# Pacing of the Pool queue's edge scatters and attribute gathers in the first phase

A Trainium2 kernel in raw Bass, reviewed for correctness before it was run.

## The reference

~~~python
import numpy as np
import jax
import jax.numpy as jnp
def _softmax(x, axis=-1):
    return jax.nn.softmax(x, axis=axis)
def _gelu(x):
    return jax.nn.gelu(x, approximate=True)
def _silu(x):
    return jax.nn.silu(x)
def _sigmoid(x):
    return jax.nn.sigmoid(x)
def _layernorm(x, axis=-1, eps=1e-05):
    m = jnp.mean(x, axis=axis, keepdims=True)
    v = jnp.var(x, axis=axis, keepdims=True)
    return (x - m) / jnp.sqrt(v + eps)
def _scatter_add(tgt, idx, src, axis=0):
    return tgt.at[idx].add(src)
def _segment_sum(src, seg, n):
    return jax.ops.segment_sum(src, seg, n)
kernel_name = 'mk_gnn_preln_d4_gnn_r16_bba598'
def setup_inputs(seed: int=0):
    np.random.seed(seed)
    _w = jnp.asarray
    def _rec_inputs():
        import jax
        import jax.numpy as jnp
        _gk = jax.random.key(seed)
        x = -0.0005121 + 1.001 * jax.random.normal(jax.random.fold_in(_gk, 1), (6250, 64), jnp.float32)
        src = jax.random.randint(jax.random.fold_in(_gk, 2), (200000,), 0, 6250, jnp.int32)
        dst = jnp.minimum((6250 * jax.random.uniform(jax.random.fold_in(_gk, 3), (200000,)) ** 2.0).astype(jnp.int32), 99999)
        _o = jnp.argsort(dst, stable=True)
        src = src[_o]
        dst = dst[_o]
        edge_attr_32 = -5.16925e-05 + 1.00005 * jax.random.normal(jax.random.fold_in(_gk, 13), (200000, 32), jnp.float32)
        edge_type_4 = jax.random.randint(jax.random.fold_in(_gk, 15), (200000,), 0, 4, jnp.int32)
        return (x, src, dst, edge_attr_32, edge_type_4)
    x, src, dst, edge_attr_32, edge_type_4 = _rec_inputs()
    def _L0_gnn_setup():
        import jax, jax.numpy as jnp
        import numpy as np
        N = 3125
        E = 50000
        H = 64
        K = 4
        STEPS = 4
        def _gru_cell(a, feat, w_ih, w_hh, b_ih, b_hh):
            gi = a @ w_ih.T + b_ih
            gh = feat @ w_hh.T + b_hh
            i_r, i_z, i_n = jnp.split(gi, 3, axis=-1)
            h_r, h_z, h_n = jnp.split(gh, 3, axis=-1)
            r = jax.nn.sigmoid(i_r + h_r)
            z = jax.nn.sigmoid(i_z + h_z)
            n = jnp.tanh(i_n + r * h_n)
            return (1.0 - z) * n + z * feat
        key = jax.random.key(seed)
        ks = jax.random.split(key, 10)
        s = 0.05
        return {'h': jax.random.normal(ks[0], (N, H), jnp.float32), 'W': jax.random.normal(ks[1], (K, H, H), jnp.float32) * s, 'b': jax.random.normal(ks[2], (K, H), jnp.float32) * s, 'w_ih': jax.random.normal(ks[3], (3 * H, H), jnp.float32) * s, 'w_hh': jax.random.normal(ks[4], (3 * H, H), jnp.float32) * s, 'b_ih': jax.random.normal(ks[5], (3 * H,), jnp.float32) * s, 'b_hh': jax.random.normal(ks[6], (3 * H,), jnp.float32) * s, 'src': jax.random.randint(ks[7], (E,), 0, N, dtype=jnp.int32), 'dst': jax.random.randint(ks[8], (E,), 0, N, dtype=jnp.int32), 'etypes': jax.random.randint(ks[9], (E,), 0, K, dtype=jnp.int32)}
    _L0_gnn_all = _L0_gnn_setup()
    _L0_gnn_in = {k: v for k, v in _L0_gnn_all.items() if k in ('W', 'b', 'w_ih', 'w_hh', 'b_ih', 'b_hh')}
    del _L0_gnn_all
    def _L1_gnn_setup():
        import jax, jax.numpy as jnp
        import numpy as np
        N_NODES = 3125
        N_EDGES = 50000
        IN_DIM = 64
        OUT_DIM = 64
        ALPHA = 0.2
        key = jax.random.key(seed)
        k1, k2, k3, k4 = jax.random.split(key, 4)
        x = jax.random.normal(k1, (N_NODES, IN_DIM), dtype=jnp.float32)
        edge_index = jax.random.randint(k2, (2, N_EDGES), 0, N_NODES, dtype=jnp.int64)
        W = jax.random.normal(k3, (OUT_DIM, IN_DIM), dtype=jnp.float32) * (1.0 / np.sqrt(IN_DIM))
        a = jax.random.normal(k4, (1, 2 * OUT_DIM), dtype=jnp.float32) * (1.0 / np.sqrt(2 * OUT_DIM))
        return {'x': x, 'edge_index': edge_index, 'W': W, 'a': a}
    _L1_gnn_all = _L1_gnn_setup()
    _L1_gnn_in = {k: v for k, v in _L1_gnn_all.items() if k in ('W', 'a')}
    del _L1_gnn_all
    def _L2_gnn_setup():
        import jax, jax.numpy as jnp
        import numpy as np
        N_SRC = 6250
        N_DST = 6250
        N_EDGES = 62500
        D = 64
        key = jax.random.key(seed)
        k1, k2, k3 = jax.random.split(key, 3)
        src_emb = jax.random.normal(k1, (N_SRC, D), dtype=jnp.float32)
        edge_src = jax.random.randint(k2, (N_EDGES,), 0, N_SRC, dtype=jnp.int64)
        edge_dst = jax.random.randint(k3, (N_EDGES,), 0, N_DST, dtype=jnp.int64)
        return {'src_emb': src_emb, 'edge_src': edge_src, 'edge_dst': edge_dst, 'num_dst': N_DST}
    _L2_gnn_all = _L2_gnn_setup()
    _L2_gnn_in = {k: v for k, v in _L2_gnn_all.items() if k in ()}
    del _L2_gnn_all
    def _L3_gnn_setup():
        import jax, jax.numpy as jnp
        import numpy as np
        N_NODES = 6250
        N_EDGES = 200000
        EDGE_OUT = 32
        HID = 128
        NODE_OUT = 64
        N_GRAPHS = 16
        key = jax.random.key(seed)
        ks = jax.random.split(key, 9)
        x = jax.random.normal(ks[0], (N_NODES, 64), dtype=jnp.float32)
        edge_index = jax.random.randint(ks[1], (2, N_EDGES), 0, N_NODES, dtype=jnp.int64)
        edge_attr = jax.random.normal(ks[2], (N_EDGES, EDGE_OUT), dtype=jnp.float32)
        u = jax.random.normal(ks[3], (N_GRAPHS, 1), dtype=jnp.float32)
        batch = jnp.sort(jax.random.randint(ks[4], (N_NODES,), 0, N_GRAPHS, dtype=jnp.int64))
        d_in = 3 * EDGE_OUT + 1
        W1 = jax.random.normal(ks[5], (d_in, HID), dtype=jnp.float32) / np.sqrt(d_in)
        b1 = jnp.zeros((HID,), dtype=jnp.float32)
        W2 = jax.random.normal(ks[6], (HID, NODE_OUT), dtype=jnp.float32) / np.sqrt(HID)
        b2 = jnp.zeros((NODE_OUT,), dtype=jnp.float32)
        return {'x': x, 'edge_index': edge_index, 'edge_attr': edge_attr, 'u': u, 'batch': batch, 'W1': W1, 'b1': b1, 'W2': W2, 'b2': b2}
    _L3_gnn_all = _L3_gnn_setup()
    _L3_gnn_in = {k: v for k, v in _L3_gnn_all.items() if k in ('u', 'W1', 'b1', 'W2', 'b2')}
    del _L3_gnn_all
    return {'x': x, 'src': src, 'dst': dst, 'edge_attr_32': edge_attr_32, 'edge_type_4': edge_type_4, 'L0_gnn_W': _L0_gnn_in['W'], 'L0_gnn_b': _L0_gnn_in['b'], 'L0_gnn_w_ih': _L0_gnn_in['w_ih'], 'L0_gnn_w_hh': _L0_gnn_in['w_hh'], 'L0_gnn_b_ih': _L0_gnn_in['b_ih'], 'L0_gnn_b_hh': _L0_gnn_in['b_hh'], 'L1_gnn_W': _L1_gnn_in['W'], 'L1_gnn_a': _L1_gnn_in['a'], 'L3_gnn_u': _L3_gnn_in['u'], 'L3_gnn_W1': _L3_gnn_in['W1'], 'L3_gnn_b1': _L3_gnn_in['b1'], 'L3_gnn_W2': _L3_gnn_in['W2'], 'L3_gnn_b2': _L3_gnn_in['b2']}
def reference(x, src, dst, edge_attr_32, edge_type_4, L0_gnn_W, L0_gnn_b, L0_gnn_w_ih, L0_gnn_w_hh, L0_gnn_b_ih, L0_gnn_b_hh, L1_gnn_W, L1_gnn_a, L3_gnn_u, L3_gnn_W1, L3_gnn_b1, L3_gnn_W2, L3_gnn_b2):
    import jax
    import jax.numpy as jnp
    def _L0_gnn_ref(h, W, b, w_ih, w_hh, b_ih, b_hh, src, dst, etypes):
        import jax, jax.numpy as jnp
        import numpy as np
        N = 3125
        E = 50000
        H = 64
        K = 4
        STEPS = 4
        def _gru_cell(a, feat, w_ih, w_hh, b_ih, b_hh):
            gi = a @ w_ih.T + b_ih
            gh = feat @ w_hh.T + b_hh
            i_r, i_z, i_n = jnp.split(gi, 3, axis=-1)
            h_r, h_z, h_n = jnp.split(gh, 3, axis=-1)
            r = jax.nn.sigmoid(i_r + h_r)
            z = jax.nn.sigmoid(i_z + h_z)
            n = jnp.tanh(i_n + r * h_n)
            return (1.0 - z) * n + z * feat
        num_nodes = h.shape[0]
        def step(feat, _):
            transformed = jnp.einsum('nd,khd->knh', feat, W) + b[:, None, :]
            msgs = transformed[etypes, src]
            a = jax.ops.segment_sum(msgs, dst, num_segments=num_nodes)
            feat = _gru_cell(a, feat, w_ih, w_hh, b_ih, b_hh)
            return (feat, None)
        feat, _ = jax.lax.scan(step, h, None, length=STEPS)
        return feat
    def _L1_gnn_ref(x, edge_index, W, a):
        import jax, jax.numpy as jnp
        import numpy as np
        N_NODES = 3125
        N_EDGES = 50000
        IN_DIM = 64
        OUT_DIM = 64
        ALPHA = 0.2
        num_nodes = x.shape[0]
        h = x @ W.T
        src, dst = (edge_index[0], edge_index[1])
        a_src = a[0, :OUT_DIM]
        a_dst = a[0, OUT_DIM:]
        e = jax.nn.leaky_relu(h[src] @ a_src + h[dst] @ a_dst, ALPHA)
        seg_max = jax.ops.segment_max(e, src, num_segments=num_nodes)
        exp_e = jnp.exp(e - seg_max[src])
        denom = jax.ops.segment_sum(exp_e, src, num_segments=num_nodes)
        attention = exp_e / denom[src]
        h_prime = jax.ops.segment_sum(attention[:, None] * h[src], dst, num_segments=num_nodes)
        return jax.nn.elu(h_prime)
    def _L2_gnn_ref(src_emb, edge_src, edge_dst, num_dst):
        import jax, jax.numpy as jnp
        import numpy as np
        N_SRC = 6250
        N_DST = 6250
        N_EDGES = 62500
        D = 64
        messages = src_emb[edge_src]
        dst_emb = jax.ops.segment_sum(messages, edge_dst, num_segments=num_dst)
        return dst_emb
    def _L3_gnn_ref(x, edge_index, edge_attr, u, batch, W1, b1, W2, b2):
        import jax, jax.numpy as jnp
        import numpy as np
        N_NODES = 6250
        N_EDGES = 200000
        EDGE_OUT = 32
        HID = 128
        NODE_OUT = 64
        N_GRAPHS = 16
        N = x.shape[0]
        row = edge_index[0]
        seg_sum = jax.ops.segment_sum(edge_attr, row, num_segments=N)
        seg_max = jax.ops.segment_max(edge_attr, row, num_segments=N)
        cnt = jax.ops.segment_sum(jnp.ones((edge_attr.shape[0], 1), edge_attr.dtype), row, num_segments=N)
        seg_mean = seg_sum / jnp.maximum(cnt, 1.0)
        seg_max = jnp.where(cnt > 0, seg_max, 0.0)
        h = jnp.concatenate([seg_sum, seg_max, seg_mean, u[batch]], axis=1)
        h = jax.nn.relu(h @ W1 + b1)
        return h @ W2 + b2
    edge_index = jnp.stack([src, dst])
    batch0 = jnp.zeros((6250,), jnp.int32)
    h = jnp.maximum(_layernorm(x, axis=-1), 0.0)
    x = x + _L0_gnn_ref(h, L0_gnn_W, L0_gnn_b, L0_gnn_w_ih, L0_gnn_w_hh, L0_gnn_b_ih, L0_gnn_b_hh, src, dst, edge_type_4)
    h = jnp.maximum(_layernorm(x, axis=-1), 0.0)
    x = x + _L1_gnn_ref(h, edge_index, L1_gnn_W, L1_gnn_a)
    h = jnp.maximum(_layernorm(x, axis=-1), 0.0)
    x = x + _L2_gnn_ref(h, src, dst, 6250)
    h = jnp.maximum(_layernorm(x, axis=-1), 0.0)
    x = x + _L3_gnn_ref(h, edge_index, edge_attr_32, L3_gnn_u, batch0, L3_gnn_W1, L3_gnn_b1, L3_gnn_W2, L3_gnn_b2)
    return x
_drawn_inputs = setup_inputs
def setup_inputs(seed=0):
    import zlib
    import numpy as np
    out = dict(_drawn_inputs(seed))
    spreads = {'L3_gnn_b1': (0.0, 2.0), 'L3_gnn_b2': (0.0, 2.0)}
    factors = {'L0_gnn_b_hh': 2.818, 'L1_gnn_a': 6.761, 'L3_gnn_u': 30.158}
    for name, (base, spread) in spreads.items():
        noise = np.random.default_rng([zlib.crc32(name.encode()), seed]).standard_normal(out[name].shape)
        drawn = base * np.exp(spread * noise) if base else spread * noise
        out[name] = jnp.asarray(drawn.astype(out[name].dtype))
    for name, factor in factors.items():
        out[name] = (out[name] * factor).astype(out[name].dtype)
    return out
~~~

## The kernel before

This version passed the check below.

Parts that the change does not touch are left out, as marked.

~~~python
import concourse.bass as bass
from concourse import mybir
from contextlib import ExitStack
from itertools import count
F32 = mybir.dt.float32
BF16 = mybir.dt.bfloat16
F16 = mybir.dt.float16
F32R = mybir.dt.float32r
I32 = mybir.dt.int32
U16 = mybir.dt.uint16
U8 = mybir.dt.uint8
ALU = mybir.AluOpType
ACT = mybir.ActivationFunctionType
AX = mybir.AxisListType
P = 128
N = 6250
NB = 49
NP = NB * P
D = 64
FA = 32
KT = 4
STEPS = 4
E = 200000
EC = 1568
ET = P * EC
HID = 128
BIG = 3.4028234663852886e38
PAD = 1e38
LP, LC = 125, 1600
SW = 2048
NCOL = (E + P - 1) // P
GC = 16
NGC = (NCOL + GC - 1) // GC
COLS = KT * NP
CB = COLS // 512
SIZE_BITS = 18
TRASH = -(-NP * COLS >> SIZE_BITS) << SIZE_BITS
MARK = 1 << 29
ALL = TRASH + P * SW
LEVELS = 18
ROUNDS = 2 * (LEVELS - 11)
OFF = 1024
HQ = NP // 2
GW = 448
NG = HQ // GW
SEG = 256
NSG = SW // SEG
LIVE = -(-E // SW)
NX = -(-LIVE * NSG // P)
XR = NX * P
APART = 64
XALL = XR * NP + P * NSG * APART
UNIT = 2.0 ** 24
PPS = KT * NB + NX
SLAB = 49
NS = EC // SLAB
LATE = 45
EXTRA_GROUP = 42
EXTRA_BLOCK = 42
LOT = 7
NL = NB // LOT
HALF = 25 * P
SPEC = 24
FIRST = 25
LANES = 10
SPARSE, FEW, AFLOAT = 240, 1, 4
QW = 1568
NQ = NP // QW
assert NCOL % GC > AFLOAT and SPARSE % GC == 0
assert LP * LC == E and LC <= SW and COLS % 512 == 0 and NP * COLS <= TRASH and ALL < MARK
assert NS * SLAB == EC and HQ == NG * GW and NQ * QW == NP and SPEC * P + D == HQ and KT < NX <= 2 * KT
def pieces(c):
    return KT if c <= NB else NX - KT
def walk():
    return [*range(NB - 4), NB, NB + 1, *range(NB - 4, NB)]
def first_pieces():
    found, n = {}, 0
    for c in walk():
        found[c] = n
        n += pieces(c)
    return found
FIRST_OF = first_pieces()
def piece_no(c, k):
    return FIRST_OF[c] + k
def widened_by():
    found, done = [], {"act": 0, "dve": 0}
    for n in range(PPS):
        both = n >= FIRST_OF[NB - 1] or FIRST_OF[NB] <= n < FIRST_OF[NB] + NX
        who = "dve" if both and n % 2 == 0 else "act"
        done[who] += 1
        found.append((who, done[who]))
    return found
WIDENED = widened_by()
RAWS, WIDES, TBUFS, DIRECT = 4, 5, 4, 4
BLOCKS = 2 * NB
def half_pieces():
    found, units = [], []
    for st in range(1, STEPS):
        for h in range(2):
            lots = [("block", c, [k, k + 1]) for c in range(NB) for k in range(0, KT, 2)]
            lots += [("extra", 0, list(range(g, min(g + 2, NX)))) for g in range(0, NX, 2)]
            for kind, c, ks in lots:
                for at, k in enumerate(ks):
                    found.append((st, h, kind, c, k, len(units), at))
                units.append((st, h, kind, c, ks, len(found) - 1))
    return found, units
PIECES, HALF_LOADS = half_pieces()
MPS = len(PIECES) // (STEPS - 1)
HALF_AT = MPS // 2
LEAD = WIDES - 1
assert MPS == 2 * (NB * KT + NX)
def by_dve(m):
    return m % 5 in (1, 3)
def nth_widened(m):
    who = by_dve(m)
    return sum(by_dve(k) == who for k in range(m + 1))
def turn(st, q):
    return BLOCKS * (st - 1) + q
def used_up_to(t):
    st, q = divmod(t, BLOCKS)
    h, c = divmod(q, NB)
    return MPS * st + HALF_AT * h + KT * (c + 1)
def loads_of(t):
    return sum(k % BLOCKS >= DIRECT for k in range(t % TBUFS, t + 1, TBUFS))
def stores_of(st, p):
    per = (NB + 1 - p % 2) // 2
    return per * (st - 1) + p // 2 + 1
def products_at():
    found, p = {}, 2
    for c in range(NB):
        for k in ((0, 2) if c % 3 == 0 else (1,)):
            if p < NB:
                found[c, k] = p
                p += 1
    assert p == NB
    return found
PRODUCTS = products_at()
MADE = {KT * c + k + 1: p for (c, k), p in PRODUCTS.items()}
SENT = {0: (0,), 1: (1,)}
for at, p in MADE.items():
    SENT[at + 2] = SENT.get(at + 2, ()) + (p,)
EXTRA_TICK = HALF_AT - 8
LUMP = 4
LUMPS = 2 * FA // LUMP
SLABS = 3
SLAB_US, STEP_US, TICK_US, LATE_US = 78, 850, 1.97, 13
def slab_turns():
    scans, stores, free = {}, {}, 2
    for n in range(NS):
        st, rest = divmod(max(LATE_US + SLAB_US * n, 0), STEP_US)
        i = int(rest / TICK_US)
        first = max(MPS * st + i if i < MPS else MPS * (st + 1) + 2, free)
        for k in range(LUMPS):
            scans[first + 2 * k] = (n, k)
        free = first + 2 * LUMPS + 2
        stores[free - 1] = n
    return scans, stores
SCANS, STORES = slab_turns()
assert len(SCANS) == NS * LUMPS and max(STORES) < MPS * (STEPS - 1)
GATHERED = {(6, 0): 1, (16, 15): 2, (27, 0): 3}
def node_rows(tile, rows):
    full = NB - 1
    return ((tile[:, 0:FIRST, :], rows[0:FIRST * P, :].rearrange("(b p) f -> p b f", p=P)),
            (tile[:, FIRST:full, :], rows[FIRST * P:full * P, :].rearrange("(b p) f -> p b f", p=P)),
            (tile[0:N - full * P, full, :], rows[full * P:N, :]))
class Chain:
    def __init__(self, eng, sem):
        self.eng, self.sem, self.n = eng, sem, 0
    def __call__(self, ins):
        self.n += 1
        ins.then_inc(self.sem, 1)
        self.eng.wait_ge(self.sem, self.n)
def in_turn(js):
    body, tail = js[:-2], js[-2:]
    return [(h, j) for j in body for h in range(2)] + [(h, j) for h in range(2) for j in tail]
def handed_over():
    n, at, cur, found = 0, [0, 0], [0, 0], []
    def run(order):
        nonlocal n
        for h, _ in order:
            n += 1
            at[h], cur[h] = n, 1 - cur[h]
    def both():
        nonlocal n
        n += 1
        for h in range(2):
            at[h], cur[h] = n, 1 - cur[h]
    for k in range(1, 11):
        run([(h, j) for j in range(k) for h in range(2)])
    both()
    both()
    run(in_turn([9, 8, 7, 6, 5, 4, 3, 2, 1, 0]))
    for k in range(12, LEVELS + 1):
        found.append([(at[h], cur[h]) for h in range(2)])
        run([(h, j) for j in range(k - 11) for h in range(2)])
        both()
        run(in_turn([9, 8, 7]))
        found.append([(at[h], cur[h]) for h in range(2)])
        run(in_turn([6, 5, 4, 3, 2, 1, 0]))
    assert cur[0] == cur[1]
    return found, n, cur[0]
TURNS, COMPARED, LAST = handed_over()
def ahead_of(k):
    return FEW if k < SPARSE else AFLOAT
def scatters_on(k):
    return 16 * ((NCOL - 1 - k) // LANES + 1)
def build(nc, x, src, dst, attr, etype, W0, b0, wih, whh, bih, bhh, W1g, a1, u3, W13, b13, W23, b23, out):
    top = ExitStack()
    class Phase(ExitStack):
        stale = []
        def __init__(self):
            super().__init__()
            self.held = []
            self.callback(self.tidy)
        def tidy(self):
            nc.all_engine_barrier()
            for s in Phase.stale:
                nc.release_semaphore(s)
            Phase.stale = self.held
            for s in self.held:
                nc.gpsimd.sem_clear(s)
    def sems(st, *names):
        made_here = [nc.alloc_semaphore(n) for n in names]
        st.held += made_here
        return made_here
    def dma_sems(*names):
        return [nc.alloc_semaphore(n) for n in names]
    made = count()
    def sb(st, name, shape, dt=F32):
        return st.enter_context(nc.sbuf_tensor(f"{name}_{next(made)}", shape, dt))
    ps_all = top.enter_context(nc.psum_tensor("ps_all", [P, 8 * 512], F32))
    def bank(b, n=1):
        return ps_all[:, b * 512:(b + n) * 512]
    def along(ap, n):
        p, k = ap.shape
        return ap.rearrange("p (k a) -> p k a", a=1).broadcast_to((p, k, n))
    def across(ap, k):
        p, n = ap.shape
        return ap.rearrange("p (a n) -> p a n", a=1).broadcast_to((p, k, n))
    def norm_dve(dve, link, X, feat, tiles, s_var, s_dev):
        t3, m1, v1, sd = tiles
        link(dve.tensor_reduce(m1[:, :], X, AX.X, ALU.add))
        link(dve.tensor_scalar(m1[:, :], m1[:, :], 1.0 / D, None, ALU.mult))
        link(dve.tensor_tensor(feat, X, along(m1[:, :], D), ALU.subtract))
        link(dve.tensor_tensor(t3, feat, feat, ALU.mult))
        link(dve.tensor_reduce(v1[:, :], t3, AX.X, ALU.add))
        dve.tensor_scalar(v1[:, :], v1[:, :], 1.0 / D, 1e-5, ALU.mult, ALU.add).then_inc(s_var, 1)
        dve.wait_ge(s_dev, 1)
        link(dve.reciprocal(sd[:, :], sd[:, :]))
        link(dve.tensor_scalar(feat, feat, 0.0, None, ALU.max))
        link(dve.tensor_tensor(feat, feat, along(sd[:, :], D), ALU.mult))
    def norm_act(act, tiles, s_var, s_dev):
        act.wait_ge(s_var, 1)
        act.activation(tiles[3][:, :], tiles[2][:, :], ACT.Sqrt).then_inc(s_dev, 1)
    def norm_tiles(st, tag):
        t3 = sb(st, tag + "t3", [P, NB, D])
        return [t3[:, :, :]] + [sb(st, tag + n, [P, NB]) for n in ("m1", "v1", "sd")]
    with top:
        mat_d = nc.dram_tensor("mat_d", (ALL, 1), U8).ap()
        mat = mat_d[0:NP * COLS, :].rearrange("(r c) a -> r (c a)", c=COLS)
        ext_d = nc.dram_tensor("ext_d", (XALL, 1), U8).ap()
        ext = ext_d[0:XR * NP, :].rearrange("(r c) a -> r (c a)", c=NP)
        msg_d = nc.dram_tensor("msg_d", (NP * KT, D), F32).ap()
        two_d = nc.dram_tensor("two_d", (NP * KT, 2 * D), F32).ap()
        csum_d = nc.dram_tensor("csum_d", (NP * NP + P, 1), F32).ap()
        csum = csum_d[0:NP * NP, :].rearrange("(r c) a -> r (c a)", c=NP)
        edge_d = nc.dram_tensor("edge_d", (NP * NP + P, 1), U8).ap()
        edges = edge_d[0:NP * NP, :].rearrange("(r c) a -> r (c a)", c=NP)
        base_d = nc.dram_tensor("base_d", (NP, NP), F16).ap()
        F_d = nc.dram_tensor("F_d", (NP, D), F32).ap()
        key2_d = nc.dram_tensor("key2_d", (P * SW,), I32).ap()
        exF_d = nc.dram_tensor("exF_d", (3, NSG, P), F32).ap()
        exT_d = nc.dram_tensor("exT_d", (XR,), I32).ap()
        exC_d = nc.dram_tensor("exC_d", (XR,), F32).ap()
        seg_d = nc.dram_tensor("seg_d", (ET, 2 * FA), F32).ap()
        car_d = nc.dram_tensor("car_d", (P, 2 * FA), F32).ap()
        dot_d = nc.dram_tensor("dot_d", (NP,), F32).ap()
        dot3_d = nc.dram_tensor("dot3_d", (3, NP), BF16).ap()
        iota = sb(top, "iota", [P, P])
        ident = sb(top, "ident", [P, P])
        tri = sb(top, "tri", [P, P])
        ones = sb(top, "ones", [P, P])
        cn_src = sb(top, "cn_src", [P, NB])
        whole = sb(top, "whole", [P, 1])
        state = sb(top, "state", [P, 2 * FA])
        endI = sb(top, "endI", [P, NB], I32)
        rowI = sb(top, "rowI", [P, NB], I32)
        cross = sb(top, "cross", [P, NB])
        ex = {n: sb(top, "ex_" + n, [P, NSG]) for n in ("src", "dst", "type", "cnt")}
        X = sb(top, "X", [P, NB, D])
        two = sb(top, "two", [P, 2 * NP])
        G, R1 = two[:, 0:NP], two[:, NP:2 * NP]
        XI = R1[:, NB * D:NB * D + NB * D].rearrange("p (b f) -> p b f", f=D)
        hot = R1[:, 0:NSG * P].rearrange("p (j n) -> p j n", n=P)
        hotB = R1[:, NSG * P:NSG * (P + NB)].rearrange("p (j n) -> p j n", n=NB)
        with Phase() as ph:
# ... lines 297 to 335 left out
            TR = [sb(ph, f"TR{k}", [P, KT, 2 * D]) for k in range(TBUFS)]
# ... lines 337 to 340 left out
            srcK = sb(ph, "srcK", [P, EC + 1])
            t32 = sb(ph, "t32", [P, 3, KT * D])
            flat = X[:, :, :].rearrange("p b f -> p (b f)")
            spare5 = ring[:, 5, :].bitcast(F32)
            RZ = [flat[:, k * 2 * GW:(k + 1) * 2 * GW].rearrange("p (k n) -> p k n", k=2) for k in range(2)]
            eq, eq2 = (flat[:, 4 * GW + k * P:4 * GW + (k + 1) * P] for k in range(2))
            exB = flat[:, 4 * GW + 2 * P:4 * GW + 5 * P].rearrange("p (k n) -> p k n", k=3)
            te = flat[:, 4 * GW + 5 * P:4 * GW + 5 * P + NX * D].rearrange("p (k m) -> p k m", m=D)
            re = flat[:, 0:NX * D].rearrange("p (k m) -> p k m", m=D)
            MK = [flat[:, 512 + k * (QW // 4):512 + (k + 1) * (QW // 4)].bitcast(U8) for k in range(2)]
            r32 = flat[:, 4 * GW + 5 * P + NX * D:4 * GW + 5 * P + NX * D + KT * D]
            idxF = idxT[:, :].bitcast(F32)
            TP = [idxF[:, k * 2 * KT * D:(k + 1) * 2 * KT * D].rearrange("p (k m) -> p k m", k=KT) for k in range(2)]
# ... lines 354 to 386 left out
            S = ring[:, 5:7, :].rearrange("p k n -> p (k n)").bitcast(F32).rearrange("p (b f) -> p b f", f=2 * D)
            raw = ring[:, 6:8, :].rearrange("p k n -> p (k n)").bitcast(U8).rearrange("p (k n) -> p k n", n=NP)
            Xb = [R1[:, k * SW:(k + 1) * SW] for k in range(2)]
            yb = R1[:, 2 * SW:2 * SW + 1024]
            raw8 = R1[:, 5120:6144].rearrange("p (k m) -> p k m", k=8)
            CS = [R1[:, k * QW:(k + 1) * QW] for k in range(2)]
            CSlast = flat[:, 0:QW]
            MKlast = flat[:, 4 * GW:4 * GW + QW // 4].bitcast(U8)
            all4 = R1[:, HQ:NP].bitcast(U16)
            slab = [wide_at[:, 0:SLAB * 2 * FA].rearrange("p (c f) -> p c f", f=2 * FA)
                    for wide_at in (R1[:, 0:SLAB * 2 * FA], spare5, R1[:, SLAB * 2 * FA:2 * SLAB * 2 * FA])]
            accs = bank(0, 7).rearrange("p (b n) -> p b n", b=7)
            psT = bank(7)[:, 0:KT * D]
            psE = [bank(k)[:, 0:KT * D] for k in range(2)]
            sumW = QW // 4
            SUMMED = {piece_no(c, KT - 1): c for c in range(NB)}
            block = ph.enter_context(nc.Block())
            def turned(b, h):
                return bank(4 * b + 2 * h, 2)
            def widened(eng, n):
                who, nth = WIDENED[n]
                eng.wait_ge(s_cva if who == "act" else s_cvd, nth)
            def widen_ready(eng, n):
                eng.wait_ge(s_ld[n % 4], 16 * (n // 4 + 1))
                if n >= 6:
                    eng.wait_ge(s_us, n - 5)
            def contracted(st, eng):
                if st == 0:
                    eng.wait_ge(s_us, PPS)
                else:
                    eng.wait_ge(s_hu, MPS * st)
            def half_widened(eng, m):
                eng.wait_ge(s_hd if by_dve(m) else s_ha, nth_widened(m))
            def half_ready(eng, m):
                u, at = PIECES[m][5:7]
                eng.wait_ge(s_lh[u % RAWS], 16 * (u // RAWS + 1))
                if m >= WIDES:
                    eng.wait_ge(s_hu, m - WIDES + 1)
                else:
                    eng.wait_ge(s_us, PPS)
                    eng.wait_ge(s_base, NB)
                return full[:, m % WIDES, :].bitcast(F32R), raw[:, u % RAWS, at * HQ:(at + 1) * HQ]
            def summed(st, h):
                return NG * (1 + 2 * (st - 1) + h)
            def placed_in(j):
                return bank(j % 4)[:, j // 4 * SEG:(j // 4 + 1) * SEG]
            def counted_in(j):
                return bank(4 + j % 4)[:, j // 4 * SEG:(j // 4 + 1) * SEG]
            @block.gpsimd
            def _(pool):
                pool.memset(ident[:, :], 0.0).then_inc(s_z, 1)
                pool.memset(ones[:, :], 1.0).then_inc(s_z, 1)
                pool.iota(iota[:, :], [[1, P]], base=0, channel_multiplier=0,
                          allow_small_or_imprecise_dtypes=True).then_inc(s_c, 1)
                pool.iota(six[:, :], [[1, 1]], base=0, channel_multiplier=1,
                          allow_small_or_imprecise_dtypes=True).then_inc(s_c, 1)
                pool.wait_ge(s_z, 2)
                pool.affine_select(out=ident[:, :], in_=ident[:, :], compare_op=ALU.not_equal, fill=1.0, base=0,
                                   pattern=[[-1, P]], channel_multiplier=1).then_inc(s_c, 1)
                pool.affine_select(out=tri[:, :], in_=ones[:, :], compare_op=ALU.is_gt, fill=0.0, base=0,
                                   pattern=[[1, P]], channel_multiplier=-1).then_inc(s_c, 1)
                pool.iota(idxT[:, :], [[1, SW]], base=0, channel_multiplier=SW).then_inc(s_c, 1)
                pool.memset(raw8, 0.0).then_inc(s_wz, 1)
                pool.memset(G[:, :], 0.0).then_inc(s_wz, 1)
                pool.wait_ge(s_keys, 1)
                pool.iota(etI, [[1, LC]], base=0, channel_multiplier=LC).then_inc(s_c, 1)
                def extra_placed():
                    pool.wait_ge(s_exo, 1)
                    pool.wait_ge(s_zx, 16 * 4)
                    for j in range(NSG):
                        pool.indirect_dma_start(ext_d, bass.IndirectOffsetOnAxis(i8["place"][:, j:j + 1], 0),
                                                one8[:, :], None).then_inc(s_xs, 16)
                def gathered(st):
                    if st == 0:
                        pool.wait_ge(s_ext, 32)
                        for k in range(3):
                            pool.wait_ge(s_td[k], 16 * ((NB + 2 - k) // 3))
                    else:
                        for p in (NB - 1, NB - 2):
                            pool.wait_ge(s_ts[p % 2], 16 * stores_of(st, p))
                    for g in range(NX):
                        pool.indirect_dma_start(te[:, g, :] if st == 0 else TRe[:, g, :], None, msg_d if st == 0 else two_d,
                                                bass.IndirectOffsetOnAxis(exT[:, g:g + 1], 0)).then_inc(s_te, 16)
                pool.wait_ge(s_zero, 16 * NB * 2)
                for k in range(NCOL):
                    g, a = divmod(k, GC)
                    if g == 0 and a % 2 == 0:
                        pool.wait_ge(s_ix, a // 2 + 1)
                        pool.wait_ge(s_ct, a // 2 + 1)
                    ahead = k - ahead_of(k)
                    if ahead >= 0:
                        pool.wait_ge(s_at[ahead % LANES], 16 * (ahead // LANES + 1))
                    if a == ahead_of(k) and g:
                        pool.sem_inc(s_done, 1)
                    col = a * P + g
                    pool.indirect_dma_start(mat_d, bass.IndirectOffsetOnAxis(idxT[:, col:col + 1], 0),
                                            cT[:, col:col + 1], None).then_inc(s_at[k % LANES], 16)
                    if k == EXTRA_GROUP * GC:
                        extra_placed()
                        gathered(0)
                for k in range(LANES):
                    pool.wait_ge(s_at[k], scatters_on(k))
                pool.sem_inc(s_done, 1)
                pool.wait_ge(s_eid, 1)
                pool.wait_ge(s_exl, 16 * 8)
                pool.wait_ge(s_mk, (NB - 1) * NQ)
                for k in range(2):
                    pool.wait_ge(s_cso[k], 16 * (NB - 1) * NQ // 2)
                for n in range(NS):
                    if n == 1:
                        pool.wait_ge(s_us, PPS - 5)
                        pool.wait_ge(s_base, NB)
                    if n == 2:
                        pool.wait_ge(s_csm, NB * NQ)
                        pool.wait_ge(s_mk, NB * NQ)
                        pool.wait_ge(s_bo, 16 * NB)
                        for k in range(2):
                            pool.wait_ge(s_cso[k], 16 * NB * NQ // 2)
                            pool.wait_ge(s_mko[k], 16 * NB * NQ // 2)
                    if n >= SLABS:
                        pool.wait_ge(s_wr[n % SLABS], 16 * (n // SLABS))
                    j, part = divmod(n - 2, 2)
                    if 0 <= j < NSG:
                        if part == 0:
                            if j:
                                pool.wait_ge(s_cw, 32 * j)
                            pool.indirect_dma_start(e1["now"][:, :], None, csum_d,
                                                    bass.IndirectOffsetOnAxis(i8["at"][:, j:j + 1], 0)).then_inc(s_cg, 16)
                        else:
                            pool.wait_ge(s_cv, j + 1)
                            pool.indirect_dma_start(csum_d, bass.IndirectOffsetOnAxis(i1["to"][:, :], 0),
                                                    e1["now"][:, :], None).then_inc(s_cw, 16)
                            pool.indirect_dma_start(edge_d, bass.IndirectOffsetOnAxis(i1["to"][:, :], 0),
                                                    one8[:, :], None).then_inc(s_cw, 16)
                    for c in range(SLAB):
                        at = n * SLAB + c
                        if (n, c) in GATHERED:
                            gathered(GATHERED[n, c])
                        if at >= LANES:
                            pool.wait_ge(s_at[at % LANES], scatters_on(at % LANES) + 16 * (at // LANES))
                        pool.indirect_dma_start(slab[n % SLABS][:, c, 0:FA], None, attr,
                                                bass.IndirectOffsetOnAxis(eid[:, at:at + 1], 0)).then_inc(s_at[at % LANES], 16)
                pool.wait_ge(s_cw, 32 * NSG)
                for k in (2, 0):
                    pool.wait_ge(s_wr[k], 16 * ((NS - 1 - k) // SLABS + 1))
                pool.memset(XI[:, NB - 1, :], 0.0).then_inc(s_xz, 1)
                pool.wait_ge(s_exl1, 1)
                for j in range(NSG):
                    pool.tensor_scalar(hot[:, j, :], iota[:, :], exL[0][:, j:j + 1], ex["cnt"][:, j:j + 1], ALU.is_equal, ALU.mult)
                    pool.tensor_scalar(hotB[:, j, :], iota[:, 0:NB], exL[1][:, j:j + 1], None, ALU.is_equal)
            @block.sync
            def _(sp):
                cut = 112
                for tile, a in ((srcI, src), (dstI, dst), (etI, etype)):
                    for lo, hi in ((0, cut), (cut, LP)):
                        sp.dma_start(tile[lo:hi, :], a[lo * LC:hi * LC].rearrange("(p c) -> p c", c=LC)).then_inc(s_in, 16)
                sp.wait_ge(s_zt, 1)
                z8 = zt.bitcast(U8)
                for b in range(NB):
                    for k in range(2):
                        sp.dma_start(mat[b * P:(b + 1) * P, k * 2 * NP:(k + 1) * 2 * NP], z8).then_inc(s_zero, 16)
                wide = ext_d[0:XR * NP, :].rearrange("(p c) a -> p (c a)", p=P)
                for k in range(4):
                    lo, hi = k * 2 * NP, min((k + 1) * 2 * NP, NX * NP)
                    sp.dma_start(wide[:, lo:hi], z8[:, 0:hi - lo]).then_inc(s_zx, 16)
                sp.wait_ge(s_zero, 16 * NB * 2)
                sp.wait_ge(s_zx, 16 * 4)
                sp.wait_ge(s_cp, NL)
                sp.wait_ge(s_k2, 1)
                sp.wait_ge(s_wt, 1)
                def sums_sent(b):
                    sp.wait_ge(s_base, b + 1)
                    sp.dma_start(base_d[b * P:(b + 1) * P, :], all4.bitcast(F16)).then_inc(s_bo, 16)
                    for o in range(NQ if b < NB - 1 else 0):
                        sp.wait_ge(s_csm, b * NQ + o + 1)
                        sp.dma_start(csum[b * P:(b + 1) * P, o * QW:(o + 1) * QW], CS[o % 2]).then_inc(s_cso[o % 2], 16)
                for c in walk():
                    if c < NB:
                        if c % 16 == 0:
                            groups = nc.values_load_multi_w_load_instructions(
                                need[0:1, c:min(c + 16, NB)], engines=(mybir.EngineType.SP,), min_val=1, max_val=NGC)[1]
                        sp.wait_ge(s_done, groups[c % 16])
                    for k in range(pieces(c)):
                        n = piece_no(c, k)
                        if n >= 4:
                            widened(sp, n - 4)
                        if c == NB and k == 0:
                            sp.wait_ge(s_xs, 16 * NSG)
                        if c < NB:
                            part = mat[c * P:(c + 1) * P, k * NP:(k + 1) * NP]
                        else:
                            g = KT * (c - NB) + k
                            part = ext[g * P:(g + 1) * P, :]
                        sp.dma_start(raw[:, n % 4, :], part).then_inc(s_ld[n % 4], 16)
                        if n - 4 in SUMMED:
                            sums_sent(SUMMED[n - 4])
                for u, (st, h, kind, c, ks, end) in enumerate(HALF_LOADS):
                    if u < RAWS:
                        widened(sp, PPS - 1 - (PPS - 1 - u) % RAWS)
                    else:
                        half_widened(sp, HALF_LOADS[u - RAWS][5])
                        if HALF_LOADS[u - RAWS][4][1:]:
                            half_widened(sp, HALF_LOADS[u - RAWS][5] - 1)
                    cols = slice(h * HQ, (h + 1) * HQ)
                    if kind == "block":
                        part = mat[c * P:(c + 1) * P, :].rearrange("p (k n) -> p k n", n=NP)[:, ks[0]:ks[-1] + 1, cols]
                    else:
                        part = ext[ks[0] * P:(ks[-1] + 1) * P, :].rearrange("(k p) n -> p k n", p=P)[:, :, cols]
                    sp.dma_start(raw[:, u % RAWS, 0:len(ks) * HQ].rearrange("p (k n) -> p k n", n=HQ), part).then_inc(s_lh[u % RAWS], 16)
                    if u == 2:
                        sums_sent(NB - 1)
                    if kind == "block" and ks[0] == 0 and NB * h + c >= DIRECT:
                        t = turn(st, NB * h + c)
                        sp.wait_ge(s_hu, used_up_to(t - TBUFS))
                        sp.wait_ge(s_ts[c % 2], 16 * stores_of(st, c))
                        sp.dma_start(TR[t % TBUFS][:, :, :].rearrange("p k m -> p (k m)"),
                                     two_d[c * P * KT:(c + 1) * P * KT, :].rearrange("(p k) m -> p (k m)", k=KT)).then_inc(s_tl[t % TBUFS], 16)
                sp.wait_ge(s_xz, 1)
                for tile, rows in node_rows(XI, x):
                    sp.dma_start(tile, rows).then_inc(s_xi, 16)
                sp.wait_ge(s_xi, 16 * 3)
            @block.tensor
            def _(pe):
                def sorting(n):
                    for t in range(ROUNDS):
                        for h in range(2):
                            at, cur = TURNS[t][h]
                            pe.wait_ge(s_cx[n], at)
                            to = turned(t % 2, h)
                            for a in range(8):
                                col = (8 * h + a) * P
# ... lines 618 to 765 left out
            def _(act):
# ... lines 767 to 839 left out
                def msgs_out(c):
                    act.wait_ge(s_tc, c + 1)
                    act.dma_start(msg_d[c * P * KT:(c + 1) * P * KT, :].rearrange("(p k) d -> p (k d)", k=KT),
                                  t32[:, c % 3, :]).then_inc(s_td[c % 3], 16)
                def parts_out(st, p):
                    own = TR[turn(st, p) % TBUFS][:, :, :] if p < DIRECT else TP[p % 2]
# ... lines 846 to 890 left out
                def stored(n):
# ... lines 892 to 900 left out
                    if part == 0 and j < NSG:
                        if j:
                            act.wait_ge(s_cv, j)
                        act.dma_start(exB, exF_d[:, j, :].rearrange("(a k) n -> a k n", a=1).broadcast_to((P, 3, P))).then_inc(s_exb, 16)
                def grown(st):
                    if st == 0:
# ... lines 907 to 956 left out
            def _(dve):
                link = Chain(dve, s_v)
                def sorting(n):
# ... lines 960 to 1034 left out
                    for k in range(12, LEVELS + 1):
# ... lines 1036 to 1044 left out
                        for h, j in in_turn([6, 5, 4, 3, 2, 1, 0]):
                            if j == 6:
                                from_psum(t + 1, h)
                            else:
                                plain(h, j)
                    assert done == COMPARED and cur == [LAST, LAST]
                    dve.wait_ge(s_cx[n], COMPARED)
                def odd_negated():
# ... lines 1053 to 1082 left out
                K = Xb[LAST]
# ... lines 1084 to 1203 left out
                def message_first(c):
                    to, own = T3[c % 3], t32[:, c % 3, :]
                    r3, t3 = (z.rearrange("p (k m) -> p k m", k=KT) for z in (r32, own))
                    dve.wait_ge(s_tm, NB + c + 1)
# ... lines 1208 to 1215 left out
                def message(st, p):
                    b = NB * st + p
                    own = t32[:, 0, :]
                    rest, t3 = (z.rearrange("p (k m) -> p k m", k=KT) for z in (r32, own))
                    dve.wait_ge(s_tm, NB + b + 1)
# ... lines 1221 to 1308 left out
                def early(c):
                    dve.wait_ge(s_tm, c + 1)
                    if c >= 3:
                        dve.wait_ge(s_td[c % 3], 16 * (c // 3))
                    dve.tensor_tensor(t32[:, c % 3, :], psE[c % 2], biasB[:, :], ALU.add).then_inc(s_tc, 1)
                def scanned(n, part):
                    own = slab[n % SLABS]
# ... lines 1316 to 1333 left out
                def fixed(j):
# ... lines 1335 to 1338 left out
                    dve.tensor_copy(i1["to"][:, :], i1["spare"][:, :])
                    link(dve.tensor_scalar(eq, exB[:, 0, :], own["src"], None, ALU.is_equal))
                    link(dve.scalar_tensor_tensor(eq2, exB[:, 1, :], own["dst"], eq, ALU.is_equal, ALU.mult))
                    link(dve.scalar_tensor_tensor(eq, exB[:, 2, :], 1.0, eq2, ALU.mult, ALU.mult,
                                                  accum_out=one["sum"]))
                    link(dve.scalar_tensor_tensor(eq, exB[:, 2, :], 0.0, eq2, ALU.is_gt, ALU.mult))
                    link(dve.scalar_tensor_tensor(eq2, iota[:, :], six[:, 0:1], eq, ALU.is_lt, ALU.mult,
                                                  accum_out=one["first"]))
# ... lines 1347 to 1422 left out
        with ExitStack() as late:
            H = sb(late, "H", [P, NB, D])
            a_s = sb(late, "a_s", [P, 2, NB])
            PC = [(j * 512, 512, 2) for j in range(6)] + [(6 * 512, P, 1)]
# ... lines 1427 to 1457 left out
            with Phase() as ph:
# ... lines 1459 to 1464 left out
                NC = 3
# ... lines 1466 to 1471 left out
                C = [sb(ph, "C0", [P, NP]), G, R1]
                M = [sb(ph, f"M{k}", [P, NP], U8) for k in range(2)]
                L = [sb(ph, f"L{k}", [P, NP]) for k in range(2)]
# ... lines 1475 to 1481 left out
                HD = [sb(ph, f"HD{k}", [P, D]) for k in range(2)]
                O = C[1]
# ... lines 1484 to 1486 left out
                NU = 12
                NE = NU + 1
                FROM = NU // 2 * 896
# ... lines 1490 to 1492 left out
                UNITS = {NU - 5: ((1, 0),), NU - 3: ((1, 1),), NU - 1: ((1, 6), (1, 2)), 0: ((2, 3),), 2: ((2, 4),), 4: ((2, 5),)}
# ... lines 1494 to 1526 left out
                NLOT = 13
                SOONER = 24
# ... lines 1529 to 1837 left out
            with ExitStack() as ph:
                ph.callback(nc.all_engine_barrier)
                ph.held = []
                NC, NW = 9, 3
# ... lines 1842 to 1851 left out
                F = H
                C = [sb(ph, f"C{k}", [P, HALF], F16) for k in range(NC)]
                W = [sb(ph, f"W{k}", [P, HALF]) for k in range(NW)]
                FR = sb(ph, "FR", [P, NB, 2 * D])
                O = two[:, NB * D:NB * D + HALF]
                rest = NB * D + HALF
                te, te2 = (two[:, rest + k * NX * D:rest + (k + 1) * NX * D].rearrange("p (g f) -> p g f", f=D) for k in range(2))
                TR = sb(ph, "TR", [P, NX, 2 * D])
                exI = sb(ph, "exI", [P, NX], I32)
                exN = sb(ph, "exN", [P, NX])
                MIDDLE, SOON = 42, 7
                NU = NB + NX
# ... lines 1864 to 1866 left out
                AHEAD = NW - 1
                BANKS = [[(j * 512, 512) for j in range(6)] + [(6 * 512, P)], [(j * 512, 512) for j in range(6)]]
                K3 = 3 * FA
                M4 = 4
                NM = (NB + M4 - 1) // M4
                FROM = NU + 14
                rest += 2 * NX * D
                sg = two[:, rest:rest + NB * K3].rearrange("p (b m) -> p b m", m=K3)
                rest += NB * K3
                assert rest + M4 * P <= 2 * NP
                has = sb(ph, "has", [P, NB])
                rc = sb(ph, "rc", [P, NB])
# ... lines 1879 to 2125 left out
_INS = ["x", "src", "dst", "edge_attr_32", "edge_type_4", "L0_gnn_W", "L0_gnn_b", "L0_gnn_w_ih", "L0_gnn_w_hh",
        "L0_gnn_b_ih", "L0_gnn_b_hh", "L1_gnn_W", "L1_gnn_a", "L3_gnn_u", "L3_gnn_W1", "L3_gnn_b1", "L3_gnn_W2",
        "L3_gnn_b2"]
def kernel(**inputs):
# ... lines 2130 to 2134 left out
    for name in _INS:
        a = np.ascontiguousarray(inputs[name])
        arrays[f"in_{name}"] = a
        args.append(nc.dram_tensor(f"in_{name}", a.shape, mybir.dt.from_np(a.dtype), kind="ExternalInput").ap())
    args.append(nc.dram_tensor("out_x", (N, D), F32, kind="ExternalOutput").ap())
# ... lines 2140 to 2143 left out
~~~

## The change

The scatters that build the edge-count matrix now all run with four in flight, in place of one in flight for the first 240 and four afterwards. The first 384 scatters are spaced by a short Pool memset into a scratch tile that is idle at that stage. The attribute gathers that run next to the GRU gates are spaced in the same way by a memset into the two message slots that later steps do not use. The aim is steady pacing of Pool's descriptor work without waiting out a full DMA round trip for each scatter.

~~~diff
--- before.py
+++ after.py
@@ -62,12 +62,13 @@
 HALF = 25 * P
 SPEC = 24
 FIRST = 25
 LANES = 10
-SPARSE, FEW, AFLOAT = 240, 1, 4
+PACED, AFLOAT = 384, 4
+BESIDE_GATES = (0, 11, 12, 21, 22, 23)
 QW = 1568
 NQ = NP // QW
-assert NCOL % GC > AFLOAT and SPARSE % GC == 0
+assert NCOL % GC > AFLOAT
 assert LP * LC == E and LC <= SW and COLS % 512 == 0 and NP * COLS <= TRASH and ALL < MARK
 assert NS * SLAB == EC and HQ == NG * GW and NQ * QW == NP and SPEC * P + D == HQ and KT < NX <= 2 * KT
 def pieces(c):
     return KT if c <= NB else NX - KT
@@ -199,10 +200,8 @@
         run(in_turn([6, 5, 4, 3, 2, 1, 0]))
     assert cur[0] == cur[1]
     return found, n, cur[0]
 TURNS, COMPARED, LAST = handed_over()
-def ahead_of(k):
-    return FEW if k < SPARSE else AFLOAT
 def scatters_on(k):
     return 16 * ((NCOL - 1 - k) // LANES + 1)
 def build(nc, x, src, dst, attr, etype, W0, b0, wih, whh, bih, bhh, W1g, a1, u3, W13, b13, W23, b23, out):
     top = ExitStack()
@@ -472,16 +471,18 @@
                     g, a = divmod(k, GC)
                     if g == 0 and a % 2 == 0:
                         pool.wait_ge(s_ix, a // 2 + 1)
                         pool.wait_ge(s_ct, a // 2 + 1)
-                    ahead = k - ahead_of(k)
+                    ahead = k - AFLOAT
                     if ahead >= 0:
                         pool.wait_ge(s_at[ahead % LANES], 16 * (ahead // LANES + 1))
-                    if a == ahead_of(k) and g:
+                    if a == AFLOAT and g:
                         pool.sem_inc(s_done, 1)
                     col = a * P + g
                     pool.indirect_dma_start(mat_d, bass.IndirectOffsetOnAxis(idxT[:, col:col + 1], 0),
                                             cT[:, col:col + 1], None).then_inc(s_at[k % LANES], 16)
+                    if k < PACED:
+                        pool.memset(exB[:, 0:2, :], 0.0)
                     if k == EXTRA_GROUP * GC:
                         extra_placed()
                         gathered(0)
                 for k in range(LANES):
@@ -525,8 +526,10 @@
                         if at >= LANES:
                             pool.wait_ge(s_at[at % LANES], scatters_on(at % LANES) + 16 * (at // LANES))
                         pool.indirect_dma_start(slab[n % SLABS][:, c, 0:FA], None, attr,
                                                 bass.IndirectOffsetOnAxis(eid[:, at:at + 1], 0)).then_inc(s_at[at % LANES], 16)
+                        if n in BESIDE_GATES:
+                            pool.memset(t32[:, 1:3, :], 0.0)
                 pool.wait_ge(s_cw, 32 * NSG)
                 for k in (2, 0):
                     pool.wait_ge(s_wr[k], 16 * ((NS - 1 - k) // SLABS + 1))
                 pool.memset(XI[:, NB - 1, :], 0.0).then_inc(s_xz, 1)
~~~

## The check

The check is the build for the chip, then a run in the instruction-level simulator with its race detector on. The run must end, and the outputs must be finite and agree with the reference within bounds. The ways it can end:

A. it passes
B. a data race: two accesses to the same memory (SBUF, PSUM or DRAM) that nothing orders, a PSUM bank conflict among them
C. a semaphore race: a wait that different increments can meet, or an increment or clear that is not ordered with a wait and can change what the wait sees
D. deadlock or hang: instructions wait on each other for ever, whether the build finds the cycle, the simulator stops, or the run times out
E. NaN or inf turns up in an output or on the way
F. wrong values: finite, but they differ from the reference by more than the check allows
G. a read of memory that was never written or still holds another tile's data, or an access out of bounds
H. the build refuses the kernel: no space, an operand or instruction that the hardware rules do not allow, or a check of the builder such as low-precision accumulation
I. the chip stops the program with an error

## The review, before the run

**Scatter window.** Every trip from k = 4 on now waits for scatter `k - AFLOAT`, on lane `ahead % LANES` at `16 * (ahead // LANES + 1)`. Four in flight over ten lanes never puts two on one lane, so each wait has one meaning. The trips from 240 on already used this form.

Two scatters in flight do not hit the same bytes by design. The keys are sorted, and `idxT` starts as an iota with a distinct value per entry, which fits trash slots that never collide.

**`s_done`.** The increment comes at `a == AFLOAT and g`, after the wait on scatter `16*g`. Every earlier scatter has been waited for by then.
- NCOL is 1563 and NGC is 98, so groups 1 to 97 give 97 increments and the tail gives one more: 98.
- The last group has 11 columns, more than 4, so its increment is reached and the remaining assert holds.
- SP's `max_val=NGC` still fits.

**Deadlock.** The memsets wait for nothing and no wait is added. DVE's static slab schedule may stall longer, but no new cycle appears.

**`memset(t32[:, 1:3, :])`, slabs 0, 11, 12, 21, 22, 23.**
- `early` writes all three slots. `msgs_out` drains them, and `gathered(0)` on Pool waits for 17, 16 and 16 stores on `s_td`, which covers all 49.
- `message(st, p)` uses only slot 0, so slabs 11 and later are clear.
- Slab 0 is tighter. `message_first(46)` and `message_first(47)` use slots 1 and 2, and the `s_us` wait comes only at `n == 1`.
- Slab 0 does wait for `s_mk >= (NB - 1) * NQ`. That is 192, the masks of blocks 0 to 47 in walk order. Those masks follow block 47's sums, which should come after its message on DVE.
- Block 48 uses slot 0. Nothing shown reads slots 1 and 2 later in the phase.

**`memset(exB[:, 0:2, :])`, k < 384.** This is the place that deserves the least trust. `exB` is a view of `X`, and the cleared part is flat columns 2048 to 2303.
- `RZ` ends at 1792, and `eq` and `eq2` at 2048. `MK` is 512 to 1295, `te` starts at 2432 and `r32` at 2880. None of them overlaps.
- `MKlast` is 1792 to 2183 and does overlap, but it belongs to block 48, the last in the walk. Its data needs far later scatters, long after k = 383.
- The ACT-queue load of `exB` belongs to the slab period, again far later, and it replaces the whole tile.
- If `X` still holds the raw node features for the first layernorm, the memset needs that norm finished before the first scatter. The only fresh gates inside the loop before the first scatter are `s_ix` and `s_ct`. The code that would show the norm's position in the DVE stream is left out. A norm placed after the sort would be a race on blocks 32 to 35.

**Memsets without an increment.** Consecutive memsets overwrite the same bytes on one in-order engine, and each core clears its own partitions with the same zeros. No Pool instruction reads the result, so the known same-engine read-after-write hazard does not arise.

The handover to `MKlast` and to the `exB` load rests on Pool order, through later SWDGE work and its completion waits. By the Trainium skill's "GPSIMD Engine Reference", Q7 cores also generate those descriptors. A detector that demands an explicit completion for each memset could still object. The `t32` memsets have no later user before the phase's closing barrier.

**Other points.** Both targets are plain fp32 SBUF views with regular strides, so Pool may write them. No PSUM is touched. The zeros enter no arithmetic, so numerics are unchanged. No SBUF is added. The removed names `ahead_of`, `SPARSE` and `FEW` have no use left in the code shown.

The visible counts and lifetimes close. The remaining doubt is the hidden use of `X` and the unsignalled memsets.

Chances: A 59, B 31, C 1, D 2, E 1, F 3, G 1, H 1, I 1.

Forecast: A.

## The result

The version failed with a data race.

~~~text
RaceCondition: Single-core race (core 0)
WRITE(X_14) without proper synchronization with prior op WRITE(X_14) which is Pool instruction #17, but this WRITE is only synchronized with Pool instructions through #14.
Prior Instruction I-72 :  PL Memset out=[dt.float32@X_14_set+2048:[[3136, 128], [1, 256]]] mode=Const constant=0 
Current Instruction I-76 :  PL Memset out=[dt.float32@X_14_set+2048:[[3136, 128], [1, 256]]] mode=Const constant=0 
~~~

## The repair

A later version passed the same check. Against the failing version:

~~~diff
--- before.py
+++ after.py
@@ -474,28 +474,32 @@
                         pool.wait_ge(s_ct, a // 2 + 1)
                     ahead = k - AFLOAT
                     if ahead >= 0:
                         pool.wait_ge(s_at[ahead % LANES], 16 * (ahead // LANES + 1))
                     if a == AFLOAT and g:
                         pool.sem_inc(s_done, 1)
                     col = a * P + g
                     pool.indirect_dma_start(mat_d, bass.IndirectOffsetOnAxis(idxT[:, col:col + 1], 0),
                                             cT[:, col:col + 1], None).then_inc(s_at[k % LANES], 16)
+                    if k == PACED:
+                        pool.wait_ge(s_z, 2 + PACED)
                     if k < PACED:
-                        pool.memset(exB[:, 0:2, :], 0.0)
+                        pool.wait_ge(s_z, 2 + k)
+                        pool.memset(exB[:, 0:2, :], 0.0).then_inc(s_z, 1)
                     if k == EXTRA_GROUP * GC:
                         extra_placed()
                         gathered(0)
                 for k in range(LANES):
                     pool.wait_ge(s_at[k], scatters_on(k))
                 pool.sem_inc(s_done, 1)
                 pool.wait_ge(s_eid, 1)
                 pool.wait_ge(s_exl, 16 * 8)
+                paused = 0
                 pool.wait_ge(s_mk, (NB - 1) * NQ)
                 for k in range(2):
                     pool.wait_ge(s_cso[k], 16 * (NB - 1) * NQ // 2)
                 for n in range(NS):
                     if n == 1:
                         pool.wait_ge(s_us, PPS - 5)
                         pool.wait_ge(s_base, NB)
                     if n == 2:
                         pool.wait_ge(s_csm, NB * NQ)
@@ -522,19 +526,21 @@
                     for c in range(SLAB):
                         at = n * SLAB + c
                         if (n, c) in GATHERED:
                             gathered(GATHERED[n, c])
                         if at >= LANES:
                             pool.wait_ge(s_at[at % LANES], scatters_on(at % LANES) + 16 * (at // LANES))
                         pool.indirect_dma_start(slab[n % SLABS][:, c, 0:FA], None, attr,
                                                 bass.IndirectOffsetOnAxis(eid[:, at:at + 1], 0)).then_inc(s_at[at % LANES], 16)
                         if n in BESIDE_GATES:
-                            pool.memset(t32[:, 1:3, :], 0.0)
+                            paused += 1
+                            pool.wait_ge(s_z, 2 + PACED + paused - 1)
+                            pool.memset(t32[:, 1:3, :], 0.0).then_inc(s_z, 1)
                 pool.wait_ge(s_cw, 32 * NSG)
                 for k in (2, 0):
                     pool.wait_ge(s_wr[k], 16 * ((NS - 1 - k) // SLABS + 1))
                 pool.memset(XI[:, NB - 1, :], 0.0).then_inc(s_xz, 1)
                 pool.wait_ge(s_exl1, 1)
                 for j in range(NSG):
                     pool.tensor_scalar(hot[:, j, :], iota[:, :], exL[0][:, j:j + 1], ex["cnt"][:, j:j + 1], ALU.is_equal, ALU.mult)
                     pool.tensor_scalar(hotB[:, j, :], iota[:, 0:NB], exL[1][:, j:j + 1], None, ALU.is_equal)
             @block.sync
~~~

## Which parts matter

Each of these was run through the same check:

- only the part of the repair at lines 483 to 484 (from `if k < PACED:`) of the failing version: failed with a data race ("RaceCondition: Single-core race (core 0) / WRITE(t32_33) without proper synchronization with prior op WRITE(t32_33) which is Pool instruction #1979, but this WRITE is only synchronized with Pool instructions through #783. / Prior Instruction I-7267 :  PL Memset out=[dt.float32@t32_33_set+256:[[768, 128], [1, 512]]] mode=Const constant=0 ")
- only the part of the repair at lines 493 to 493 (from `pool.wait_ge(s_mk, (NB - 1) * NQ)`) of the failing version: failed with a data race, as before
- the repair without its part at lines 483 to 484 (from `if k < PACED:`) of the failing version: failed with a data race, as before
- the repair without its part at lines 531 to 531 (from `pool.memset(t32[:, 1:3, :], 0.0)`) of the failing version: failed with a data race ("RaceCondition: Single-core race (core 0) / WRITE(t32_33) without proper synchronization with prior op WRITE(t32_33) which is Pool instruction #1979, but this WRITE is only synchronized with Pool instructions through #783. / Prior Instruction I-7267 :  PL Memset out=[dt.float32@t32_33_set+256:[[768, 128], [1, 512]]] mode=Const constant=0 ")

## Why

The fault is a memset that is repeated on the same bytes with no completion signal. The line is `pool.memset(exB[:, 0:2, :], 0.0)`, run for every `k < PACED`. It has no `.then_inc`, so no wait in the code shown can name its completion before the next trip's memset writes.

The tool's trip can be counted. Assume each of the first 384 trips adds two counted Pool instructions, a scatter and a memset, and that waits and `sem_inc` add none. The run with only the first part of the repair reports order through #783. That part ends with `pool.wait_ge(s_z, 2 + PACED)`, so #783 is the memset of k = 383. Going back 2 * 383 = 766 gives #17 for the memset of k = 0, the prior instruction in the message. The current one is then the memset of k = 1.

Between these two there is no wait at all. At k = 1, `a % 2 == 0` is false and `ahead` is 1 - 4 = -3. Only a scatter is issued, so the order reached still stops at #14, before the loop.

The same count explains the second message.
- From 783, the remaining 1563 - 384 = 1179 scatters lead to 1962.
- The 8 extra scatters and the 7 gathers of `gathered(0)` lead to 1977.
- The first attribute gather is 1978 and its memset is 1979.

So #1979 is the first `pool.memset(t32[:, 1:3, :], 0.0)`, at n = 0, c = 0, and the memset after it is unordered with it.

That message also shows that waits on DMA completions did not help. Many `s_at` waits on scatters issued after #783 had passed, and the order still stood at #783. In this run, completions of DMAs issued by Pool did not carry the order over Pool's own instructions past #783.

The repair adds `.then_inc(s_z, 1)` to both memsets and a wait before each. Two increments on `s_z` exist from setup. Trip k waits for 2 + k, which needs the k earlier pacing memsets. The slab memsets wait for `2 + PACED + paused - 1`, from 386 up. Only Pool raises `s_z` in the code shown, and each wait needs every earlier increment. This is real completion order, not only silence.

The runs show that both memsets need it. The first part alone moves the race to `t32`. The repair without the `t32` part gives that same race. The repair without the `exB` part fails as before; past that race, the first slab wait would need `s_z` at 386 while it stays at 2 (not run). The line `paused = 0` alone changes nothing. It only initialises the counter.

The wait at `k == PACED` was not run separately. It drains the last `exB` memset, and the first slab wait asks for the same value later. Whether an earlier user of `exB` or `MKlast` needs it is not settled.

The wider scatter window, the `s_done` point and the removed constants are untouched by the repair and passed with it. The gap between ids I-72 and I-76 would fit three ids for the scatter of k = 1 and one for its memset; how order through #14 came about is not explained by what is shown.

## On a chip

Probably only the checker objects to the reported pair: by the Trainium skill's "GPSIMD Engine Reference", each Pool core serves its own 16 partitions of every instruction, and both memsets put the same zeros there, so either order leaves the same bytes. This is inferred from that page and the code, with no chip run shown. A later writer that took over `exB` without a completion signal would be a separate exposure, which nothing shown measures.

## The review in hindsight

The review found the right place and gave B 31, but chose A. The step that went wrong is "Consecutive memsets overwrite the same bytes on one in-order engine, and each core clears its own partitions with the same zeros." That argues that the final bytes are harmless. The check asks whether the two writes are ordered. The next sentence, "No Pool instruction reads the result", closes only read-after-write and leaves write-after-write open.

The review then wrote that "A detector that demands an explicit completion for each memset could still object" and left it as a doubt. It stands in the paragraph on the handover to later users, and the memset of the next trip is not named there.

The code could have raised the odds before any run. Pool's own setup signals its memsets with `.then_inc(s_z, 1)` and runs `pool.wait_ge(s_z, 2)` before its `affine_select`. `Chain` does the same on DVE after each instruction passed to it. The page the review cited also says that completion does not hold back the next Pool instruction. Tracing k = 0 to k = 1 would have shown no wait between two writes of one range.

The counts for `s_done`, the scatter lanes and the overlaps of `exB` and `t32` agree with the repaired version, which kept those counts and ranges and passed.

## What to carry to other kernels

When an instruction is added only for its duration and writes scratch in a loop, check its own previous trip as a second writer of the same bytes. In this hand-synchronised code, program order on Pool did not satisfy the race detector, even though both writes store the same constant. Give each such write an increment and wait for it before the next. Waits on DMAs issued from the same engine did not advance the detector's order over that engine's own instructions here, and both copies of the pattern had to be repaired.
